# A change to a kernel

A Trainium2 kernel in Tile. Each change is traced through the code before it is run; then its result is given, and at the end why.

## The inputs

From the reference program:

~~~python
kernel_name = 'mk_gnn_preln_d1_gnn_r8_08bc4e'
_drawn_inputs = setup_inputs
def setup_inputs(seed: int=0):
    np.random.seed(seed)
    _w = jnp.asarray
    def _rec_inputs():
        import jax
        import jax.numpy as jnp
        _gk = jax.random.key(seed)
        x = -0.0003713 + 1 * jax.random.normal(jax.random.fold_in(_gk, 1), (12500, 128), jnp.float32)
        _s = jax.random.randint(jax.random.fold_in(_gk, 2), (200000,), 0, 12500, jnp.int32)
        _d = jax.random.randint(jax.random.fold_in(_gk, 3), (200000,), 0, 12500, jnp.int32)
        _loop = jnp.arange(12500, dtype=jnp.int32)
        src = jnp.concatenate([_s, _d, _loop])
        dst = jnp.concatenate([_d, _s, _loop])
        _o = jnp.argsort(dst, stable=True)
        src = src[_o]
        dst = dst[_o]
        edge_attr_48 = -4.21973e-05 + 0.999841 * jax.random.normal(jax.random.fold_in(_gk, 12), (412500, 48), jnp.float32)
        return (x, src, dst, edge_attr_48)
    x, src, dst, edge_attr_48 = _rec_inputs()
    def _L0_gnn_setup():
        import jax, jax.numpy as jnp
        import numpy as np
        N_NODES = 12500
        N_EDGES = 200000
        NODE_DIM = 128
        EDGE_DIM = 48
        GLOBAL_DIM = 64
        N_GRAPHS = 64
        HIDDEN = 256
        key = jax.random.key(seed)
        ks = jax.random.split(key, 9)
        nodes = jax.random.normal(ks[0], (N_NODES, NODE_DIM), dtype=jnp.float32)
        edges = jax.random.normal(ks[1], (N_EDGES, EDGE_DIM), dtype=jnp.float32)
        edge_index = jax.random.randint(ks[2], (2, N_EDGES), 0, N_NODES, dtype=jnp.int64)
        batch = jnp.sort(jax.random.randint(ks[3], (N_NODES,), 0, N_GRAPHS, dtype=jnp.int64))
        graph_globals = jax.random.normal(ks[4], (N_GRAPHS, GLOBAL_DIM), dtype=jnp.float32)
        in_dim = NODE_DIM + EDGE_DIM + GLOBAL_DIM
        s1 = 1.0 / np.sqrt(in_dim)
        s2 = 1.0 / np.sqrt(HIDDEN)
        W1 = jax.random.uniform(ks[5], (in_dim, HIDDEN), minval=-s1, maxval=s1, dtype=jnp.float32)
        b1 = jax.random.uniform(ks[6], (HIDDEN,), minval=-s1, maxval=s1, dtype=jnp.float32)
        W2 = jax.random.uniform(ks[7], (HIDDEN, NODE_DIM), minval=-s2, maxval=s2, dtype=jnp.float32)
        b2 = jax.random.uniform(ks[8], (NODE_DIM,), minval=-s2, maxval=s2, dtype=jnp.float32)
        return {'nodes': nodes, 'edges': edges, 'edge_index': edge_index, 'batch': batch, 'graph_globals': graph_globals, 'W1': W1, 'b1': b1, 'W2': W2, 'b2': b2}
    _L0_gnn_all = _L0_gnn_setup()
    _L0_gnn_in = {k: v for k, v in _L0_gnn_all.items() if k in ('graph_globals', 'W1', 'b1', 'W2', 'b2')}
    del _L0_gnn_all
    return {'x': x, 'src': src, 'dst': dst, 'edge_attr_48': edge_attr_48, 'L0_gnn_graph_globals': _L0_gnn_in['graph_globals'], 'L0_gnn_W1': _L0_gnn_in['W1'], 'L0_gnn_b1': _L0_gnn_in['b1'], 'L0_gnn_W2': _L0_gnn_in['W2'], 'L0_gnn_b2': _L0_gnn_in['b2']}
def setup_inputs(seed=0):
    import zlib
    import numpy as np
    out = dict(_drawn_inputs(seed))
    spreads = {}
    factors = {'L0_gnn_b1': 4.149}
    for name, (base, spread) in spreads.items():
        noise = np.random.default_rng([zlib.crc32(name.encode()), seed]).standard_normal(out[name].shape)
        drawn = base * np.exp(spread * noise) if base else spread * noise
        out[name] = jnp.asarray(drawn.astype(out[name].dtype))
    for name, factor in factors.items():
        out[name] = (out[name] * factor).astype(out[name].dtype)
    return out
~~~

## The kernel

This version passes the check below.

~~~python
from contextlib import ExitStack
import concourse.bass as bass
import concourse.tile as tile
from concourse import mybir
from concourse.bass import ds
from concourse._compat import with_exitstack
F32 = mybir.dt.float32
I32 = mybir.dt.int32
AF = mybir.ActivationFunctionType
OP = mybir.AluOpType
AX = mybir.AxisListType
DVE = mybir.EngineType.DVE
PSUM = bass.MemoryType.PSUM
P = 128
EPS = 1e-5
@with_exitstack
def kernel_body(
    ctx: ExitStack,
    tc: tile.TileContext,
    x: bass.AP,
    dst: bass.AP,
    edge_attr: bass.AP,
    graph_globals: bass.AP,
    W1: bass.AP,
    b1: bass.AP,
    W2: bass.AP,
    b2: bass.AP,
    out: bass.AP,
):
    nc = tc.nc
    N, D = x.shape
    E, DE = edge_attr.shape
    G = graph_globals.shape[1]
    H = W1.shape[1]
    NH = H // P
    HI = 64
    K2 = HI + DE
    T = 6
    CE = P * T
    CG = 3
    GE = CG * CE
    W = 32
    BEFORE, STEP = 40, 24
    WG = STEP * (CG - 1) + W
    NCH = E // CE
    NGF = NCH // CG
    TAIL = E - NCH * CE
    assert NCH % CG == 0 and TAIL % T == 0 and 0 < TAIL
    TP = TAIL // T
    NG = NGF + 1
    PER = 11
    SPAN = GE * N * PER // E
    EACH = -(-SPAN // PER)
    NGP = -(-NG // PER) * PER
    HALF = GE * N // (2 * E)
    SLACK = 47
    def centre(g):
        return SPAN * (g // PER) + EACH * (g % PER) + HALF
    def low(g):
        return max(0, min(N - 1, centre(g) - SLACK))
    def high(g):
        return max(0, min(N - 1, centre(g) + SLACK))
    blocks = []
    n0 = 0
    if N % (4 * P):
        assert N % (4 * P) % 2 == 0 and N % (4 * P) <= 2 * P
        blocks.append((0, N % (4 * P) // 2, 2))
        n0 = N % (4 * P)
    while n0 < N:
        r = 4 if N - n0 > 4 * P else 2
        blocks.append((n0, P, r))
        n0 += r * P
    NBL = len(blocks)
    NS = NG // 2
    assert NG % 2 == 0
    ready = [max(g for g in range(NG) if low(g) - BEFORE < a + m * r) // 2 for a, m, r in blocks]
    parts = [(0, 30)]
    while parts[-1][0] + parts[-1][1] < NCH:
        c0 = parts[-1][0] + parts[-1][1]
        parts.append((c0, min(126, NCH - c0)))
    const = ctx.enter_context(tc.tile_pool(name="const", bufs=1))
    rel = const.tile([P, NCH, T], F32)
    relt = const.tile([P, T], F32)
    aggT = const.tile([DE, N + BEFORE + HI], F32)
    at_i = const.tile([1, NGP], I32)
    bad = const.tile([1, 1], I32)
    ident = const.tile([P, P], F32)
    iota = const.tile([P, HI], F32)
    ones = const.tile([P, 1], F32)
    eps = const.tile([P, 1], F32)
    over = const.tile([P, 1], F32)
    w1h = const.tile([D, H], F32)
    w1a = const.tile([P, H], F32)
    w1u = const.tile([G, H], F32)
    w2 = const.tile([P, NH, D], F32)
    b1_sb = const.tile([P, NH], F32)
    u = const.tile([G, 1], F32)
    b2_sb = const.tile([P, D], F32)
    bias = const.tile([P, NH], F32)
    def load_edges(e, c0, n):
        nc.sync.dma_start(
            e[:, :n], edge_attr[c0 * CE:(c0 + n) * CE].rearrange("(c p t) d -> p c (t d)", p=P, t=T))
    def load_tail(e):
        nc.sync.dma_start(e[:TP, 0], edge_attr[NCH * CE:E].rearrange("(p t) d -> p (t d)", t=T))
    def rows_of(ap, a, m, r):
        return ap[a:a + m * r].rearrange("(p r) d -> p (r d)", r=r)
    def by_rows(m):
        k = m - m % 16
        return [(0, k)] + ([(k, m)] if k < m else [])
    fast = ExitStack()
    with fast:
        ep = fast.enter_context(tc.tile_pool(name="edges", bufs=14))
        ohp = fast.enter_context(tc.tile_pool(name="oh", bufs=4))
        dp = fast.enter_context(tc.tile_pool(name="dst", bufs=2))
        xp = fast.enter_context(tc.tile_pool(name="x", bufs=4))
        mp = fast.enter_context(tc.tile_pool(name="mlp", bufs=2))
        ps_agg = fast.enter_context(tc.tile_pool(name="ps_agg", bufs=1, space=PSUM))
        ps_t = fast.enter_context(tc.tile_pool(name="ps_t", bufs=1, space=PSUM))
        ps_h = fast.enter_context(tc.tile_pool(name="ps_h", bufs=2, space=PSUM))
        ps_o = fast.enter_context(tc.tile_pool(name="ps_o", bufs=1, space=PSUM))
        one = fast.enter_context(tc.tile_pool(name="once", bufs=1))
        NACC = 4
        acc = [ps_agg.tile([P, 512], F32, name=f"ps{i}") for i in range(NACC)]
        NCK = 2 * len(parts) + 2
        chk = one.tile([P, NCK + 1], F32)
        offrow = one.tile([1, 126], F32)
        off = one.tile([126, 1], F32)
        mids = one.tile([1, NGP], I32)
        cen = one.tile([1, NGP], F32)
        dev = one.tile([1, NGP], F32)
        devc = one.tile([1, NGP], F32)
        edges, onehots, xs, scale, shift, xbs, ht, hids, pos, outs = ({} for _ in range(10))
        banks, dsts, reps = {}, {}, {}
        def load_dst(i):
            c0, rows = parts[i]
            di = dp.tile([126, CE], I32, name="di")
            md = dp.tile([126, 1], I32, name="md")
            with nc.allow_non_contiguous_dma(reason="one number a row"):
                nc.sync.dma_start(
                    md[:rows],
                    dst[c0 * CE:(c0 + rows) * CE].rearrange("(g e) -> g e", e=GE)[:, GE // 2:GE // 2 + 1]
                    .to_broadcast([rows // CG, CG]))
            nc.sync.dma_start(di[:rows], dst[c0 * CE:(c0 + rows) * CE].rearrange("(c e) -> c e", e=CE))
            dsts[i] = di, md
        def shift_dst(i):
            c0, rows = parts[i]
            di, md = dsts[i]
            sub = dp.tile([126, 1], F32, name="sub")
            nc.vector.tensor_tensor(sub[:rows], md[:rows], off[:rows], OP.add)
            df = dp.tile([126, CE], F32, name="df")
            nc.vector.tensor_scalar(df[:rows], di[:rows], sub[:rows], None, OP.subtract)
            dsts[i] = df
        def spread_dst(i, h):
            c0, rows = parts[i]
            dv = dsts[i].rearrange("c (p t) -> c t p", t=T)
            pt = ps_t.tile([P, 512], F32, name="pt")
            for t in range(3):
                nc.tensor.transpose(pt[:, t * rows:(t + 1) * rows], dv[:rows, 3 * h + t, :], ident[:rows, :rows])
            nc.scalar.copy(
                rel[:, c0:c0 + rows, 3 * h:3 * h + 3].rearrange("p c t -> p t c"),
                pt[:, :3 * rows].rearrange("p (t c) -> p t c", t=3))
        def outside(v, n, m, col):
            sc = mp.tile([P, CE], F32, name="sc")
            nc.scalar.activation(sc[:n, :m], v, AF.Relu, scale=-1.0, accum_out=chk[:n, col:col + 1])
            nc.scalar.activation(sc[:n, :m], v, AF.Relu, bias=over[:n], accum_out=chk[:n, col + 1:col + 2])
        def check_dst(i):
            rows = parts[i][1]
            outside(dsts[i][:rows], rows, CE, 2 * i)
        def load(g):
            e = ep.tile([P, CG, T * DE], F32, name="e")
            if g < NGF:
                load_edges(e, g * CG, CG)
            else:
                load_tail(e)
            edges[g] = e
        def onehot(s):
            oh = ohp.tile([P, 2, CG * T, W], F32, name="oh")
            n = 2 * CG if 2 * s + 1 < NGF else CG
            def compare(to, k, m, r):
                nc.vector.tensor_tensor(
                    to, iota[:k, None, :W].to_broadcast([k, m, W]), r[:, :, None].to_broadcast([k, m, W]), OP.is_equal)
            compare(oh.rearrange("p g n w -> p (g n) w")[:, :n * T], P, n * T,
                    rel[:, 2 * s * CG:2 * s * CG + n, :].rearrange("p c t -> p (c t)"))
            if n == CG:
                compare(oh[:TP, 1, :T], TP, T, relt[:TP])
            onehots[s] = oh
        def aggregate(s):
            es, oh, ps = (edges.pop(2 * s), edges.pop(2 * s + 1)), onehots.pop(s), acc[s % NACC]
            for i in range(CG * T):
                c, t = i // T, i % T
                for h in range(2):
                    if 2 * s + h < NGF:
                        k, at, last = P, STEP * c, CG * T
                    else:
                        k, at, last = TP, STEP, T
                    if i < last:
                        nc.tensor.matmul(
                            ps[HI * h:HI * h + DE, at:at + W], es[h][:k, c, t * DE:(t + 1) * DE], oh[:k, h, i, :],
                            start=(i == 0), stop=(i == last - 1), skip_group_check=True)
        def add(s):
            for h in range(2):
                g = 2 * s + h
                _, v = nc.values_load_multi_w_load_instructions(
                    at_i[0:1, g:g + 1], engines=[DVE], min_val=low(g), max_val=high(g),
                    skip_runtime_bounds_check_because="clamped to these on the chip")
                a, w = (0, WG) if g < NGF else (STEP, W)
                to = aggT[:DE, ds(v[0] + a, w)]
                nc.vector.tensor_tensor(to, to, acc[s % NACC][HI * h:HI * h + DE, a:a + w], OP.add)
        def load_x(j):
            a, m, r = blocks[j]
            xt = xp.tile([P, 4, D], F32, name="xt")
            xv = xt.rearrange("p r d -> p (r d)")[:, :r * D]
            for p0, p1 in by_rows(m):
                nc.sync.dma_start(xv[p0:p1], rows_of(x, a + p0 * r, p1 - p0, r))
            xs[j] = xt
        def stats(j):
            a, m, r = blocks[j]
            st = mp.tile([P, 4, 6], F32, name="st")
            mv = mp.tile([P, 4, 2], F32, name="mv")
            for q in range(r):
                nc.vector.bn_stats(st[:m, q, :], xs[j][:m, q, :])
            for q in range(r):
                nc.vector.bn_aggr(mv[:m, q, :], st[:m, q, :])
            scale[j] = st, mv
        def root(j):
            a, m, r = blocks[j]
            st, mv = scale[j]
            sc = mp.tile([P, 4], F32, name="sc4")
            nc.scalar.activation(sc[:m, :r], mv[:m, :r, 1], AF.Sqrt, bias=eps[:m])
            scale[j] = sc, mv
        def factors(j):
            a, m, r = blocks[j]
            sc, mv = scale[j]
            sh = mp.tile([P, 4], F32, name="sh4")
            nc.vector.reciprocal(sc[:m, :r], sc[:m, :r])
            nc.vector.scalar_tensor_tensor(sh[:m, :r], mv[:m, :r, 0], -1.0, sc[:m, :r], OP.mult, OP.mult)
            scale[j], shift[j] = sc, sh
        def plus_b2(j):
            a, m, r = blocks[j]
            xb = mp.tile([P, 4, D], F32, name="xb", bufs=4)
            nc.gpsimd.tensor_tensor(xb[:m, :r], xs[j][:m, :r], b2_sb[:m, None, :].to_broadcast([m, r, D]), OP.add)
            xbs[j] = xb
        def normal(j):
            a, m, r = blocks[j]
            xn = mp.tile([P, 4, D], F32, name="xn")
            for q in range(r):
                nc.scalar.activation(xn[:m, q], xs[j][:m, q], AF.Relu,
                                     bias=shift[j][:m, q:q + 1], scale=scale[j][:m, q:q + 1])
            ht[j] = xn
        def turn(j):
            a, m, r = blocks[j]
            pt = ps_t.tile([P, 512], F32, name="pt")
            for q in range(r):
                nc.tensor.transpose(pt[:, q * m:(q + 1) * m], ht[j][:m, q], ident[:m, :m])
            ht[j] = pt
        def keep(j):
            a, m, r = blocks[j]
            hT = mp.tile([P, 4 * P], F32, name="hT")
            nc.scalar.copy(hT[:, :m * r].rearrange("d (p r) -> d r p", r=r),
                           ht[j][:, :m * r].rearrange("d (r p) -> d r p", r=r))
            ht[j] = hT
        def bank(j, h):
            n = blocks[j][1] * blocks[j][2]
            small = n <= 256
            if h == 0 or not small:
                banks[j] = ps_h.tile([P, 512], F32, name="ph")
            return n, small, banks[j][:, 256 * h * small:256 * h * small + n]
        def first_h(j):
            for h in range(NH):
                n, small, ph = bank(j, h)
                nc.tensor.matmul(ph, w1h[:, h * P:(h + 1) * P], ht[j][:, :n], start=(h == 0 or not small),
                                 stop=False, skip_group_check=True)
                hids[j, h] = ph
        def repeat(j):
            a, m, r = blocks[j]
            rp = mp.tile([P, 4 * P], F32, name="rp")
            nc.scalar.copy(rp[HI:K2, :m * r], aggT[:DE, BEFORE + a:BEFORE + a + m * r])
            reps[j] = rp
        def first_a(j):
            a, m, r = blocks[j]
            n = m * r
            two = j in reps
            for q in range(0, n, 256):
                w = min(256, n - q)
                for h in range(NH):
                    if h and two:
                        nc.tensor.matmul(hids[j, h][:, q:q + w], w1a[HI:K2, h * P:(h + 1) * P], reps[j][HI:K2, q:q + w],
                                         start=False, stop=True, skip_group_check=True)
                    else:
                        c = BEFORE + a + q
                        nc.tensor.matmul(hids[j, h][:, q:q + w], w1a[:DE, h * P:(h + 1) * P], aggT[:DE, c:c + w],
                                         start=False, stop=True, skip_group_check=True)
        def relu(j):
            a, m, r = blocks[j]
            hids[j] = mp.tile([P, NH, 4, P], F32, name="hid")
            for h in range(NH):
                nc.scalar.activation(hids[j][:, h, :r, :m], hids.pop((j, h)).rearrange("h (p r) -> h r p", r=r),
                                     AF.Relu, bias=bias[:, h:h + 1])
        def second(j):
            a, m, r = blocks[j]
            pos[j] = ps_o.tile([P, 4, D], F32, name="po")
            for q in range(r):
                for h in range(NH):
                    nc.tensor.matmul(pos[j][:m, q], hids[j][:, h, q, :m], w2[:, h], start=(h == 0), stop=(h == NH - 1))
        def result(j):
            a, m, r = blocks[j]
            ot = mp.tile([P, 4, D], F32, name="ot", bufs=3)
            nc.vector.tensor_tensor(ot[:m, :r], pos[j][:m, :r], xbs[j][:m, :r], OP.add)
            outs[j] = ot
        def store(j):
            a, m, r = blocks[j]
            ov = outs[j].rearrange("p r d -> p (r d)")[:, :r * D]
            for p0, p1 in by_rows(m):
                nc.sync.dma_start(rows_of(out, a + p0 * r, p1 - p0, r), ov[p0:p1])
        def load_weights():
            nc.gpsimd.dma_start(w1h, W1[0:D])
            nc.gpsimd.dma_start(w1a[0:DE], W1[D:D + DE])
            nc.gpsimd.dma_start(w1a[HI:K2], W1[D:D + DE])
            nc.gpsimd.dma_start(w1u, W1[D + DE:D + DE + G])
            with nc.allow_non_contiguous_dma(reason="a few hundred numbers, once"):
                nc.gpsimd.dma_start(b1_sb, b1.rearrange("(a p) -> p a", p=P))
                nc.gpsimd.dma_start(u, graph_globals[0:1].rearrange("a g -> g a"))
            nc.gpsimd.dma_start(w2, W2.rearrange("(a p) d -> p a d", p=P))
            nc.gpsimd.dma_start(b2_sb, b2[None, :].to_broadcast([P, D]))
        def bias_of_globals():
            pb = ps_o.tile([P, 4, D], F32, name="po")
            pv = pb.rearrange("p r d -> p (r d)")
            for h in range(NH):
                nc.tensor.matmul(pv[:, h:h + 1], w1u[:, h * P:(h + 1) * P], u, start=True, stop=True)
            nc.vector.tensor_tensor(bias, pv[:, :NH], b1_sb, OP.add)
        def places():
            mf = one.tile([1, NGP], F32)
            nc.vector.tensor_copy(mf, mids)
            nc.vector.tensor_tensor(dev, mf, cen, OP.subtract)
            nc.vector.tensor_scalar(devc, dev, float(-SLACK), float(SLACK), OP.max, OP.min)
            nc.vector.tensor_tensor(mf, devc, cen, OP.add)
            nc.vector.tensor_scalar(at_i, mf, 0.0, float(N - 1), OP.max, OP.min)
        def deviation():
            nc.vector.tensor_tensor(dev, dev, devc, OP.subtract)
            nc.vector.tensor_tensor(devc, dev, dev, OP.mult)
            nc.vector.tensor_reduce(chk[0:1, NCK:NCK + 1], devc[:, :NG], AX.X, OP.max)
        def tail_dst():
            di = one.tile([P, T], I32)
            md = one.tile([P, 1], I32)
            ta = NCH * CE
            with nc.allow_non_contiguous_dma(reason="84 numbers, once"):
                nc.sync.dma_start(di[:TP], dst[ta:E].rearrange("(p t) -> p t", t=T))
                nc.sync.dma_start(md[:TP], dst[None, ta + TAIL // 2:ta + TAIL // 2 + 1].to_broadcast([TP, 1]))
            sub = one.tile([P, 1], F32)
            nc.vector.tensor_scalar(sub[:TP], md[:TP], float(STEP - BEFORE), None, OP.add)
            nc.vector.tensor_scalar(relt[:TP], di[:TP], sub[:TP], None, OP.subtract)
            outside(relt[:TP], TP, T, 2 * len(parts))
        def verdict():
            worst = one.tile([P, 1], F32)
            nc.vector.tensor_reduce(worst, chk, AX.X, OP.max)
            pw = ps_o.tile([P, 4, D], F32, name="po")
            pv = pw.rearrange("p r d -> p (r d)")
            nc.tensor.matmul(pv[0:1, :1], worst, ones, start=True, stop=True)
            nc.vector.tensor_scalar(bad, pv[0:1, :1], 0.0, 1.0, OP.max, OP.min)
        AHEAD = 10
        EARLY = 2
        with tc.manual_schedule():
            load_dst(0)
            nc.gpsimd.memset(mids, 0)
            with nc.allow_non_contiguous_dma(reason="a number a group, once"):
                nc.scalar.dma_start(
                    mids[:, :NGF],
                    dst[:NGF * GE].rearrange("(a g e) -> a g e", a=1, e=GE)[:, :, GE // 2])
                nc.scalar.dma_start(
                    mids[:, NGF:NG], dst[None, NCH * CE + TAIL // 2:NCH * CE + TAIL // 2 + 1])
            nc.gpsimd.iota(offrow, pattern=[[0, 42], [STEP, CG]], base=-BEFORE, channel_multiplier=0,
                           allow_small_or_imprecise_dtypes=True)
            nc.gpsimd.memset(ones, 1.0)
            nc.gpsimd.memset(ident, 0.0)
            nc.gpsimd.affine_select(out=ident, in_=ident, compare_op=OP.not_equal, fill=1.0, base=0,
                                    pattern=[[-1, P]], channel_multiplier=1)
            nc.gpsimd.iota(iota, pattern=[[1, HI]], base=0, channel_multiplier=0,
                           allow_small_or_imprecise_dtypes=True)
            nc.gpsimd.iota(cen, pattern=[[SPAN, NGP // PER], [EACH, PER]], base=HALF, channel_multiplier=0,
                           allow_small_or_imprecise_dtypes=True)
            ZN = 16
            zw = -(-aggT.shape[1] // ZN)
            def zero(i):
                nc.gpsimd.memset(aggT[:, i * zw:min((i + 1) * zw, aggT.shape[1])], 0.0)
            zero(0)
            nc.gpsimd.memset(eps, EPS)
            nc.gpsimd.memset(over, float(1 - W))
            nc.gpsimd.memset(chk, 0.0)
            warm = one.tile([P, 1], F32)
            nc.scalar.activation(warm, eps, AF.Sqrt, bias=eps)
            for ps in acc:
                nc.vector.memset(ps[:, :WG], 0.0)
            po = ps_o.tile([P, 4, D], F32, name="po")
            pv = po.rearrange("p r d -> p (r d)")
            nc.tensor.matmul(pv[:126, :1], offrow, ones[0:1], start=True, stop=True)
            nc.vector.tensor_copy(off, pv[:126, :1])
            for g in range(2):
                load(g)
            shift_dst(0)
            spread_dst(0, 0)
            spread_dst(0, 1)
            load_x(0)
            load_dst(1)
            for g in range(2, AHEAD):
                load(g)
            onehot(0)
            places()
            for g in range(1, EARLY):
                onehot(g)
            load_weights()
            check_dst(0)
            todo = {}
            def at_step(g, f, *a):
                todo.setdefault(g, []).append((f, a))
            start = [r + 2 for r in ready]
            start[0] += 2
            at_step(start[0] - 1, bias_of_globals)
            at_step(2, deviation)
            for i in range(1, len(parts)):
                need = parts[i][0] // (2 * CG)
                s0 = max(1, need - 7)
                if i > 1:
                    at_step(max(1, need - 15), load_dst, i)
                at_step(s0, shift_dst, i)
                at_step(s0 + 1, spread_dst, i, 0)
                at_step(s0 + 1, spread_dst, i, 1)
                at_step(s0 + 2, check_dst, i)
            at_step(NS - 20, tail_dst)
            at_step(NS - 10, verdict)
            for i in range(1, ZN):
                at_step(max(1, (11 * i - 10) // 2), zero, i)
            for j in range(NBL):
                s = start[j]
                last = NBL - j if j >= NBL - 2 else 0
                n = max(0, s - 8) if not last else start[NBL - 3] - 5 + last % 2
                if j:
                    at_step(max(0, n - 4), load_x, j)
                at_step(n, stats, j)
                at_step(n + 1, root, j)
                at_step(n + 1, factors, j)
                at_step(n + 2, normal, j)
                at_step(n + 2, plus_b2, j)
                if not last:
                    at_step(s - 1, turn, j)
                    at_step(s - 1, keep, j)
                    if blocks[j][2] == 4:
                        at_step(s, repeat, j)
                    at_step(s, first_h, j)
                    at_step(s, first_a, j)
                    at_step(s, relu, j)
                    at_step(s + 1, second, j)
                    at_step(s + 2, result, j)
                    at_step(s + 3, store, j)
            x1, x2 = NBL - 2, NBL - 1
            for g, f, j in ((NS - 3, turn, x1), (NS - 3, keep, x1), (NS - 1, turn, x2), (NS - 1, keep, x2),
                            (NS - 1, first_h, x1), (NS - 1, first_h, x2),
                            (NS, first_a, x1), (NS, relu, x1), (NS + 1, first_a, x2), (NS + 1, relu, x2),
                            (NS + 1, second, x1), (NS + 1, result, x1), (NS + 1, store, x1),
                            (NS + 1, second, x2), (NS + 1, result, x2), (NS + 1, store, x2)):
                at_step(g, f, j)
            for s in range(max(todo) + 1):
                for g in (2 * s + AHEAD, 2 * s + AHEAD + 1):
                    if g < NG:
                        load(g)
                for f, a in todo.get(s, []):
                    f(*a)
                if s < NS:
                    aggregate(s)
                if 0 < s <= NS:
                    add(s - 1)
                if s + EARLY < NS:
                    onehot(s + EARLY)
    isbad = nc.values_load(bad[0:1, 0:1], min_val=0, max_val=1,
                           skip_runtime_bounds_check_because="clamped to 0..1 on the chip")
    with tc.If(isbad >= 1):
        WA = HI
        BA = 100
        assert N % BA == 0
        with tc.tile_pool(name="any", bufs=1) as ap, tc.tile_pool(
            name="ps_any", bufs=1, space=PSUM
        ) as pp:
            lo_row = ap.tile([1, NCH + 1], I32, name="lo_row")
            hi_row = ap.tile([1, NCH + 1], I32, name="hi_row")
            nc.gpsimd.memset(aggT, 0.0)
            def limits(df, rows, c0):
                sp = ap.tile([P, 2], F32, name="sp")
                nc.vector.tensor_reduce(sp[:rows, 0:1], df, AX.X, OP.min)
                nc.vector.tensor_reduce(sp[:rows, 1:2], df, AX.X, OP.max)
                nc.vector.tensor_scalar(sp[:rows], sp[:rows], 0.0, float(N - 1), OP.max, OP.min)
                for s, row in ((0, lo_row), (1, hi_row)):
                    pr = pp.tile([1, P], F32, name="pr")
                    nc.tensor.transpose(pr[:, :rows], sp[:rows, s:s + 1], ident[:rows, :rows])
                    nc.vector.tensor_copy(row[:, c0:c0 + rows], pr[:, :rows])
                return sp
            for c0 in range(0, NCH, P):
                rows = min(P, NCH - c0)
                di = ap.tile([P, CE], I32, name="di2")
                nc.sync.dma_start(di[:rows], dst[c0 * CE:(c0 + rows) * CE].rearrange("(c e) -> c e", e=CE))
                df = ap.tile([P, CE], F32, name="df2")
                nc.vector.tensor_copy(df[:rows], di[:rows])
                sp = limits(df[:rows], rows, c0)
                nc.vector.tensor_scalar(df[:rows], df[:rows], sp[:rows, 0:1], None, OP.subtract)
                dv = df.rearrange("c (p t) -> c t p", t=T)
                for t in range(T):
                    pt = pp.tile([P, P], F32, name="pt2")
                    nc.tensor.transpose(pt[:, :rows], dv[:rows, t, :], ident[:rows, :rows])
                    nc.scalar.copy(rel[:, c0:c0 + rows, t], pt[:, :rows])
            ta = NCH * CE
            d1 = ap.tile([1, TAIL], I32, name="d1")
            nc.sync.dma_start(d1, dst[None, ta:E])
            f1 = ap.tile([1, TAIL], F32, name="f1")
            nc.vector.tensor_copy(f1, d1)
            sp = limits(f1, 1, NCH)
            nc.vector.tensor_scalar(f1, f1, sp[0:1, 0:1], None, OP.subtract)
            for t in range(T):
                pt = pp.tile([P, P], F32, name="pt2")
                nc.tensor.transpose(pt[:TP, :1], f1.rearrange("c (p t) -> c t p", t=T)[:, t, :], ident[:1, :1])
                nc.scalar.copy(relt[:TP, t:t + 1], pt[:TP, :1])
            def windows(e, r_view, c, k):
                lo, hi = [nc.values_load(row[0:1, c], min_val=0, max_val=N - 1,
                                         skip_runtime_bounds_check_because="clamped to 0..N-1 on the chip")
                          for row in (lo_row, hi_row)]
                r = ap.tile([P, T], F32, name="r")
                nc.vector.tensor_scalar(r[:k], r_view, float(WA), None, OP.add)
                with tc.For_i(lo, hi + 1, WA) as at:
                    at = nc.s_assert_within(at, 0, N - 1, skip_runtime_bounds_check_because="at most hi")
                    nc.vector.tensor_scalar(r[:k], r[:k], float(-WA), None, OP.add)
                    oh = ap.tile([P, T, WA], F32, name="oh2")
                    nc.vector.tensor_tensor(oh[:k], iota[:k, None, :].to_broadcast([k, T, WA]),
                                            r[:k, :, None].to_broadcast([k, T, WA]), OP.is_equal)
                    ps = pp.tile([DE, WA], F32, name="ps2")
                    for t in range(T):
                        nc.tensor.matmul(ps, e[:k, t * DE:(t + 1) * DE], oh[:k, t, :],
                                         start=(t == 0), stop=(t == T - 1))
                    to = aggT[:DE, ds(at + BEFORE, WA)]
                    nc.vector.tensor_tensor(to, to, ps, OP.add)
            with tc.For_i(0, NCH, 1) as c:
                e = ap.tile([P, T * DE], F32, name="e2")
                nc.sync.dma_start(e, edge_attr[ds(c * CE, CE)].rearrange("(p t) d -> p (t d)", t=T))
                windows(e, rel[:, ds(c, 1), :].rearrange("p c t -> p (c t)"), ds(c, 1), P)
            e = ap.tile([P, 1, T * DE], F32, name="e3")
            load_tail(e)
            windows(e[:, 0], relt[:TP], slice(NCH, NCH + 1), TP)
            with tc.For_i(0, N, BA) as a:
                xt = ap.tile([P, D], F32, name="xt2")
                nc.sync.dma_start(xt[:BA], x[ds(a, BA)])
                st = ap.tile([P, 6], F32, name="st2")
                mv = ap.tile([P, 2], F32, name="mv2")
                sc = ap.tile([P, 1], F32, name="sc2")
                sh = ap.tile([P, 1], F32, name="sh2")
                nc.vector.bn_stats(st[:BA], xt[:BA])
                nc.vector.bn_aggr(mv[:BA], st[:BA])
                nc.scalar.activation(sc[:BA], mv[:BA, 1:2], AF.Sqrt, bias=eps[:BA])
                nc.vector.reciprocal(sc[:BA], sc[:BA])
                nc.vector.scalar_tensor_tensor(sh[:BA], mv[:BA, 0:1], -1.0, sc[:BA], OP.mult, OP.mult)
                xn = ap.tile([P, D], F32, name="xn2")
                nc.scalar.activation(xn[:BA], xt[:BA], AF.Relu, bias=sh[:BA], scale=sc[:BA])
                pt = pp.tile([P, P], F32, name="pt2")
                nc.tensor.transpose(pt[:, :BA], xn[:BA], ident[:BA, :BA])
                hT = ap.tile([P, BA], F32, name="hT2")
                nc.scalar.copy(hT, pt[:, :BA])
                ag = ap.tile([P, BA], F32, name="ag2")
                nc.vector.tensor_copy(ag[:DE], aggT[:, ds(a + BEFORE, BA)])
                hid = ap.tile([P, NH, BA], F32, name="hid2")
                for h in range(NH):
                    ph = pp.tile([P, BA], F32, name="ph2")
                    nc.tensor.matmul(ph, w1h[:, h * P:(h + 1) * P], hT, start=True, stop=False)
                    nc.tensor.matmul(ph, w1a[:DE, h * P:(h + 1) * P], ag[:DE], start=False, stop=True)
                    nc.scalar.activation(hid[:, h], ph, AF.Relu, bias=bias[:, h:h + 1])
                po = pp.tile([P, D], F32, name="po2")
                for h in range(NH):
                    nc.tensor.matmul(po[:BA], hid[:, h], w2[:, h], start=(h == 0), stop=(h == NH - 1))
                ot = ap.tile([P, D], F32, name="ot2")
                nc.vector.tensor_tensor(ot[:BA], po[:BA], xt[:BA], OP.add)
                nc.vector.tensor_tensor(ot[:BA], ot[:BA], b2_sb[:BA], OP.add)
                nc.sync.dma_start(out[ds(a, BA)], ot[:BA])
_INS = ["x", "dst", "edge_attr_48", "L0_gnn_graph_globals", "L0_gnn_W1", "L0_gnn_b1", "L0_gnn_W2", "L0_gnn_b2"]
_OUTS = [((12500, 128), "float32")]
def kernel(**inputs):
    import numpy as _np
    import concourse.bacc as _bacc
    import concourse.tile as _tile
    from concourse import mybir as _mybir
    from concourse.bass_utils import run_bass_kernel_spmd as _run
    nc = _bacc.Bacc("TRN2", target_bir_lowering=False, num_devices=1)
    arrays, args = {}, []
    for name in _INS:
        a = _np.ascontiguousarray(inputs[name])
        arrays[f"in_{name}_dram"] = a
        args.append(nc.dram_tensor(f"in_{name}_dram", a.shape, _mybir.dt.from_np(a.dtype), kind="ExternalInput").ap())
    for i, (shape, dtype) in enumerate(_OUTS):
        dt = _mybir.dt.from_np(_np.dtype(dtype))
        args.append(nc.dram_tensor(f"out_{i}_dram", shape, dt, kind="ExternalOutput").ap())
    with _tile.TileContext(nc) as tc:
        kernel_body(tc, *args)
    r = _run(nc, [arrays], core_ids=[0])
    got = tuple(r.results[0][f"out_{i}_dram"] for i in range(len(_OUTS)))
    return got[0]
~~~

## The check

Each version is built for the chip and then run in the instruction-level simulator with its race detector on. The run must end, and the outputs must be finite and agree with the reference within bounds. A version can fail by a data race, a semaphore race, a deadlock, NaN or inf, wrong values, a read of memory that it has not written, or a refusal by the build. The simulator fills memory that was never written with NaN and refuses most reads of bytes that still belong to an earlier tile. Tile gives a tile its slot at its first write; tiles of one tag take their slots in the order in which the code first writes them, while other ready work may be reordered; a deadlock over slots is found when the kernel is built.

## Change 1, to the kernel above

~~~diff
--- before.py
+++ after.py
@@ -131,16 +131,16 @@
         devc = one.tile([1, NGP], F32)
         edges, onehots, xs, scale, shift, xbs, ht, hids, pos, outs = ({} for _ in range(10))
         banks, dsts, reps = {}, {}, {}
-        def load_dst(i):
+        def load_dst(i, by):
             c0, rows = parts[i]
             di = dp.tile([126, CE], I32, name="di")
             md = dp.tile([126, 1], I32, name="md")
+            nc.sync.dma_start(di[:rows], dst[c0 * CE:(c0 + rows) * CE].rearrange("(c e) -> c e", e=CE))
             with nc.allow_non_contiguous_dma(reason="one number a row"):
-                nc.sync.dma_start(
+                by.dma_start(
                     md[:rows],
                     dst[c0 * CE:(c0 + rows) * CE].rearrange("(g e) -> g e", e=GE)[:, GE // 2:GE // 2 + 1]
                     .to_broadcast([rows // CG, CG]))
-            nc.sync.dma_start(di[:rows], dst[c0 * CE:(c0 + rows) * CE].rearrange("(c e) -> c e", e=CE))
             dsts[i] = di, md
         def shift_dst(i):
             c0, rows = parts[i]
@@ -153,7 +153,8 @@
         def spread_dst(i, h):
             c0, rows = parts[i]
             dv = dsts[i].rearrange("c (p t) -> c t p", t=T)
-            pt = ps_t.tile([P, 512], F32, name="pt")
+            pool, name = (ps_o, "po") if h and not i else (ps_t, "pt")
+            pt = pool.tile([P, 512], F32, name=name)
             for t in range(3):
                 nc.tensor.transpose(pt[:, t * rows:(t + 1) * rows], dv[:rows, 3 * h + t, :], ident[:rows, :rows])
             nc.scalar.copy(
@@ -184,9 +185,9 @@
             if n == CG:
                 compare(oh[:TP, 1, :T], TP, T, relt[:TP])
             onehots[s] = oh
-        def aggregate(s):
-            es, oh, ps = (edges.pop(2 * s), edges.pop(2 * s + 1)), onehots.pop(s), acc[s % NACC]
-            for i in range(CG * T):
+        def aggregate(s, part):
+            es, oh, ps = (edges[2 * s], edges[2 * s + 1]), onehots[s], acc[s % NACC]
+            for i in range(part * CG * T // 2, (part + 1) * CG * T // 2):
                 c, t = i // T, i % T
                 for h in range(2):
                     if 2 * s + h < NGF:
@@ -298,7 +299,7 @@
                                      AF.Relu, bias=bias[:, h:h + 1])
         def second(j):
             a, m, r = blocks[j]
-            pos[j] = ps_o.tile([P, 4, D], F32, name="po")
+            pos[j] = ps_o.tile([P, 512], F32, name="po").rearrange("p (r d) -> p r d", r=4)
             for q in range(r):
                 for h in range(NH):
                     nc.tensor.matmul(pos[j][:m, q], hids[j][:, h, q, :m], w2[:, h], start=(h == 0), stop=(h == NH - 1))
@@ -323,8 +324,7 @@
             nc.gpsimd.dma_start(w2, W2.rearrange("(a p) d -> p a d", p=P))
             nc.gpsimd.dma_start(b2_sb, b2[None, :].to_broadcast([P, D]))
         def bias_of_globals():
-            pb = ps_o.tile([P, 4, D], F32, name="po")
-            pv = pb.rearrange("p r d -> p (r d)")
+            pv = ps_o.tile([P, 512], F32, name="po")
             for h in range(NH):
                 nc.tensor.matmul(pv[:, h:h + 1], w1u[:, h * P:(h + 1) * P], u, start=True, stop=True)
             nc.vector.tensor_tensor(bias, pv[:, :NH], b1_sb, OP.add)
@@ -353,14 +353,13 @@
         def verdict():
             worst = one.tile([P, 1], F32)
             nc.vector.tensor_reduce(worst, chk, AX.X, OP.max)
-            pw = ps_o.tile([P, 4, D], F32, name="po")
-            pv = pw.rearrange("p r d -> p (r d)")
+            pv = ps_o.tile([P, 512], F32, name="po")
             nc.tensor.matmul(pv[0:1, :1], worst, ones, start=True, stop=True)
             nc.vector.tensor_scalar(bad, pv[0:1, :1], 0.0, 1.0, OP.max, OP.min)
         AHEAD = 10
         EARLY = 2
         with tc.manual_schedule():
-            load_dst(0)
+            load_dst(0, nc.scalar)
             nc.gpsimd.memset(mids, 0)
             with nc.allow_non_contiguous_dma(reason="a number a group, once"):
                 nc.scalar.dma_start(
@@ -390,82 +389,89 @@
             nc.scalar.activation(warm, eps, AF.Sqrt, bias=eps)
             for ps in acc:
                 nc.vector.memset(ps[:, :WG], 0.0)
-            po = ps_o.tile([P, 4, D], F32, name="po")
-            pv = po.rearrange("p r d -> p (r d)")
+            pv = ps_o.tile([P, 512], F32, name="po")
             nc.tensor.matmul(pv[:126, :1], offrow, ones[0:1], start=True, stop=True)
             nc.vector.tensor_copy(off, pv[:126, :1])
-            for g in range(2):
-                load(g)
             shift_dst(0)
             spread_dst(0, 0)
             spread_dst(0, 1)
+            for g in range(4):
+                load(g)
             load_x(0)
-            load_dst(1)
-            for g in range(2, AHEAD):
+            for g in range(4, 6):
                 load(g)
-            onehot(0)
+            load_dst(1, nc.sync)
+            for g in range(6, 8):
+                load(g)
+            load_x(1)
+            for g in range(8, AHEAD):
+                load(g)
+            for s in range(EARLY):
+                onehot(s)
             places()
-            for g in range(1, EARLY):
-                onehot(g)
             load_weights()
             check_dst(0)
             todo = {}
-            def at_step(g, f, *a):
-                todo.setdefault(g, []).append((f, a))
+            def at_half(h, f, *a):
+                todo.setdefault(h, []).append((f, a))
             start = [r + 2 for r in ready]
-            start[0] += 2
-            at_step(start[0] - 1, bias_of_globals)
-            at_step(2, deviation)
+            start[0] += 1
+            at_half(2 * start[0] - 1, bias_of_globals)
+            at_half(5, deviation)
             for i in range(1, len(parts)):
                 need = parts[i][0] // (2 * CG)
-                s0 = max(1, need - 7)
+                s0 = 2 * max(2, need - 7)
                 if i > 1:
-                    at_step(max(1, need - 15), load_dst, i)
-                at_step(s0, shift_dst, i)
-                at_step(s0 + 1, spread_dst, i, 0)
-                at_step(s0 + 1, spread_dst, i, 1)
-                at_step(s0 + 2, check_dst, i)
-            at_step(NS - 20, tail_dst)
-            at_step(NS - 10, verdict)
+                    at_half(2 * max(1, need - 15), load_dst, i, nc.sync)
+                at_half(s0, shift_dst, i)
+                at_half(s0 + 1, spread_dst, i, 0)
+                at_half(s0 + 2, spread_dst, i, 1)
+                at_half(s0 + 3, check_dst, i)
+            at_half(2 * NS - 40, tail_dst)
+            at_half(2 * NS - 20, verdict)
             for i in range(1, ZN):
-                at_step(max(1, (11 * i - 10) // 2), zero, i)
+                at_half(max(4, 11 * i - 10), zero, i)
             for j in range(NBL):
-                s = start[j]
+                s = 2 * start[j]
                 last = NBL - j if j >= NBL - 2 else 0
-                n = max(0, s - 8) if not last else start[NBL - 3] - 5 + last % 2
-                if j:
-                    at_step(max(0, n - 4), load_x, j)
-                at_step(n, stats, j)
-                at_step(n + 1, root, j)
-                at_step(n + 1, factors, j)
-                at_step(n + 2, normal, j)
-                at_step(n + 2, plus_b2, j)
+                n = s - (6, 8)[j] if j < 2 else s - 12
+                if last:
+                    n = 2 * start[NBL - 3] - 10 + 2 * (last % 2)
+                if j > 1:
+                    at_half(max(0, n - 10), load_x, j)
+                at_half(n, stats, j)
+                at_half(n + 2, root, j)
+                at_half(n + 3, factors, j)
+                at_half(n + 4, normal, j)
+                at_half(n + 4, plus_b2, j)
                 if not last:
-                    at_step(s - 1, turn, j)
-                    at_step(s - 1, keep, j)
+                    t = 2 * start[j - 1] + 5 if j else s - 1
+                    at_half(t, turn, j)
+                    at_half(t, keep, j)
                     if blocks[j][2] == 4:
-                        at_step(s, repeat, j)
-                    at_step(s, first_h, j)
-                    at_step(s, first_a, j)
-                    at_step(s, relu, j)
-                    at_step(s + 1, second, j)
-                    at_step(s + 2, result, j)
-                    at_step(s + 3, store, j)
-            x1, x2 = NBL - 2, NBL - 1
-            for g, f, j in ((NS - 3, turn, x1), (NS - 3, keep, x1), (NS - 1, turn, x2), (NS - 1, keep, x2),
-                            (NS - 1, first_h, x1), (NS - 1, first_h, x2),
-                            (NS, first_a, x1), (NS, relu, x1), (NS + 1, first_a, x2), (NS + 1, relu, x2),
-                            (NS + 1, second, x1), (NS + 1, result, x1), (NS + 1, store, x1),
-                            (NS + 1, second, x2), (NS + 1, result, x2), (NS + 1, store, x2)):
-                at_step(g, f, j)
-            for s in range(max(todo) + 1):
+                        at_half(s, repeat, j)
+                    at_half(s, first_h, j)
+                    at_half(s, first_a, j)
+                    at_half(s, relu, j)
+                    at_half(s + 3, second, j)
+                    at_half(s + 6, result, j)
+                    at_half(s + 7, store, j)
+            x1, x2, h = NBL - 2, NBL - 1, 2 * NS
+            for g, f, j in ((h - 5, turn, x1), (h - 5, keep, x1), (h - 2, turn, x2), (h - 2, keep, x2),
+                            (h - 1, first_h, x1), (h - 1, first_h, x2),
+                            (h, first_a, x1), (h, relu, x1), (h + 2, first_a, x2), (h + 2, relu, x2),
+                            (h + 2, second, x1), (h + 2, result, x1), (h + 2, store, x1),
+                            (h + 2, second, x2), (h + 2, result, x2), (h + 2, store, x2)):
+                at_half(g, f, j)
+            for s in range(max(todo) // 2 + 1):
                 for g in (2 * s + AHEAD, 2 * s + AHEAD + 1):
                     if g < NG:
                         load(g)
-                for f, a in todo.get(s, []):
-                    f(*a)
-                if s < NS:
-                    aggregate(s)
+                for part in range(2):
+                    for f, a in todo.get(2 * s + part, []):
+                        f(*a)
+                    if s < NS:
+                        aggregate(s, part)
                 if 0 < s <= NS:
                     add(s - 1)
                 if s + EARLY < NS:
~~~

### Trace

1. The diff, hunk by hunk.
 - `load_dst(i, by)`: the `di` load goes first; `md` is issued from a chosen queue.
 - `spread_dst`: call (0, 1) takes a tile of tag "po" in `ps_o` (`bufs=1`).
 - `aggregate(s, part)`: nine of the 18 values of `i` per part; the dictionaries are no longer popped.
 - `second`, `bias_of_globals`, `verdict`, the `off` matmul: "po" becomes [P, 512].
 - Prologue: loads reordered, `load_x(1)` moved there, `places()` after both one-hots.
 - Schedule: steps become half steps; `turn`, `second`, `result`, `store`, `stats` and others move.

2. Constants. E = 412500 and CE = 768, so NCH = 537, TAIL = 84, NGF = 179, NG = 180, NS = 90. SPAN = 2304·12500·11/412500 = 768, EACH = 70, HALF = 34. `blocks` holds (0, 106, 2), 23 blocks of 4 rows and two of 2 rows, so NBL = 26. Block k ends at row 212 + 512k for k = 1..23. `parts` starts at chunks 0, 30, 156, 282, 408, 534.

3. `load_dst`. Does moving `md` to the ACT queue break anything? ACT issues hardware-generated DMAs, with no cast here (int32 to int32). `shift_dst` reads both tiles, and Tile places the waits. Each row count is a multiple of CG. Closed.

4. `spread_dst(0, 1)` in "po". The `off` tile is read by `tensor_copy(off, ...)` before this call, then 3·30 = 90 columns are written and copied by ACT. PSUM totals 4 + 1 + 2 + 1 = 8 banks, as before. The next user, `bias_of_globals`, comes at half 7. Closed.

5. `aggregate` halves: part 0 runs i = 0..8, part 1 runs 9..17. `start` falls at i = 0 and `stop` at 17; the tail half has T = 6, so it ends inside part 0. The clear of the has_written bits applies to the bank and the quadrants written, as the Trainium skill states in its PSUM page; h = 0 writes partitions 0–47 and h = 1 writes 64–111, in different quadrants. No other group lands in that bank between the parts. Does leaving the tiles in the dictionaries hold their slots? `xs` is never popped either, and 26 blocks rotate through four slots. Live `e` tiles at step s are 2s..2s+11, twelve of 14.

6. `zero(i)` against `add`. zw = 788. `zero(1)` runs at half 4; column 788 is first reachable when centre + 127 > 788, which is g = 10 counting whole columns, or g = 9 at 664 + 127 = 791. So `add(4)` in step 5 is the first user. `zero(15)` is at half 155, and column 11820 needs g near 167. Order holds.

7. `spread_dst` against `onehot`. Part 1: shift at half 4, spreads at 5 and 6 (step 3, part 0). `onehot(5)`, the first reader of chunk 30, is called at the end of step 3. Part 5: spreads at 165 and 166; `onehot(89)` comes in step 87. Closed.

8. `first_a` still sits at half 2·start, with `start` = ready + 2, so every `add` up to `ready` precedes it. For block 0, start = 4 and ready = 1. The final blocks: `first_a` 24 at half 180 follows `add(88)` of step 89, and 25 at half 182 follows `add(89)` of step 90.

9. `xn`, two slots, at the end. start[23] = 88, so `normal(23)` is at 168, `normal(24)` at 170, `normal(25)` at 172, while `turn(23)` is at 2·84 + 5 = 173. `normal(25)` needs the slot that `turn(23)` frees. Is that a cycle? `normal(25)` waits on ACT; PE reaches `turn(23)` needing only `normal(23)`, a `pt` freed by copies at 165–166, and the earlier `aggregate(86, 0)`, none of it behind `normal(25)`. No cycle.

10. Other two-slot tags. `mv` 25 at 168 follows `factors(23)` at 167. `sc4` 25 at 170 follows `normal(23)` at 168. `hT` 25 at 178 follows `first_h(23)` at 176. `hid` 25 at 182 follows `second(23)` at 179. All in order.

11. The single "po" slot. A block holds it from `second` at 2·start + 3 to `result` at 2·start + 6, where before it was one step to the next. Does another user fall inside such an interval? `verdict` is at `2 * NS - 20` = half 160. Block 20 ends at row 10452; `ready` takes the largest g with centre(g) < 10452 + 87 = 10539. centre(150) = 768·13 + 70·7 + 34 = 10508 qualifies and centre(151) = 10578 does not. So ready = 75, start = 77, `second(20)` is at half 157 and `result(20)` at half 160: the same half as `verdict`.

12. Order inside half 160. `at_half(2 * NS - 20, verdict)` is registered before the loop over `j`, and `todo` lists run in registration order. So `verdict` is emitted before `result(20)`.

13. Following `verdict`: its matmul into "po" needs the slot held by `pos[20]`, which is free only after `result(20)`, a `nc.vector.tensor_tensor`. Next comes `nc.vector.tensor_scalar(bad, pv[0:1, :1], ...)`, which needs that matmul. Both are Vector instructions, and under `tc.manual_schedule()` the `bad` instruction stands ahead of `result(20)`. The engine's queue is strict FIFO, so the cycle is: `bad` waits for the PE matmul, the matmul waits for the slot, the slot waits for `result(20)`, and that stands behind `bad`.

14. Was this crossing in the earlier schedule? There `second(20)` was at step 78, `result(20)` at 79 and `verdict` at 80, with the next `second(21)` at 81. The slot was free, so the passing version gives no cover.

15. `bias_of_globals` at half 7 precedes `second(0)` at 11. Consecutive blocks start at least 6 halves apart, so `second(j+1)` comes no earlier than s + 9, after `result(j)` at s + 6. Only `verdict` crosses.

16. Weighing. Everything else traced closes. The cycle over the lone "po" slot depends only on shapes, and it arises on every run if manual scheduling keeps code order on the Vector engine; only a scheduler moving `result(20)` ahead would escape it. The forecast is a slot deadlock, most likely found while building.

Verdict before the run: it deadlocks (chance of passing: 8 in 100).

### Result

The version deadlocked.

~~~text
DeadlockException: Deadlock detected!
Tile xb_5895 (needed by I-5896, InstTensorTensor from kernel.py::242) is waiting for a slot of tag 'xb' (without tag= or offset=, a tile's tag is its name) of pool 'mlp' (bufs=4); all of that tag's slots are held by xb_5080, xb_5276, xb_5555, xb_5833.
Tile po_5532 (needed by I-5533, InstMatmult from kernel.py::357) is waiting for a slot of tag 'po' (without tag= or offset=, a tile's tag is its name) of pool 'ps_o' (bufs=1); all of that tag's slots are held by po_5425.
If the tiles on a line above must be live at the same time, raise bufs= for their tag or give some of them another tag.
  line 600, in kernel: with _tile.TileContext(nc) as tc:
~~~

## Trying a fix

Steps 11 to 13 found it. po_5532, from line 357, is the tile of `verdict`; po_5425, which holds the slot, is `pos[20]`, awaiting `result(20)`. xb_5895 is block 24's tile: its four holders belong to blocks 20 to 23, so it waits on `result(20)` too.

~~~diff
--- before.py
+++ after.py
@@ -429,5 +429,5 @@
                 at_half(s0 + 3, check_dst, i)
             at_half(2 * NS - 40, tail_dst)
-            at_half(2 * NS - 20, verdict)
+            at_half(2 * NS - 12, verdict)
             for i in range(1, ZN):
                 at_half(max(4, 11 * i - 10), zero, i)
~~~

Half 168 lies between `result(21)` at 166 and `second(22)` at 171, so "po" is free and `xb` can rotate. It also follows `check_dst(5)` at 167, whose columns `verdict` at 160 read too early. The new risk is that those last three chunks now count towards `bad`; their windows should fit, since the passing version aggregates them through the same ones. The tight `xn` rotation at 172 was traced without a cycle, so passing is likely. Chance of passing: 88 in 100.

The patched version passed the check.

The run confirms that with `verdict` at half 168 the build gets past the slot cycle and the check passes; the patched version was not run on a chip. The fault is cured, and all that is given up is that `bad` is computed eight halves later. The earlier gap in cover, `check_dst(5)` after `verdict`, is closed by the order in the code; the run does not show that bad indices there would set `bad`.

## Why change 1 failed

The rule that decides the case: a slot is reused only after its holder's last accessor. It comes from the message and from the releases that Tile generates per tile. With one slot, any other user of tag `po` emitted between `second` and `result` of a block must wait for an instruction that the code writes later, and a cycle follows where that instruction stands behind the user's own on one engine.

In the original kernel the schedule protected these lines: `result(20)` came at step 79, `verdict` at step 80 and `second(21)` at step 81. At half 168 the patched version has such a gap again.

On a chip. The build stops while the instructions are being ordered, so no program exists and nothing reaches a chip.

The trace in hindsight. The forecast was right, and steps 11 to 13 decided it. Recounting gives 75, 77, 157 and 160 again.

Step 6 has one false alternative, "g = 10 counting whole columns": centre(9) is 664, so the last column it can reach is 790, which is past 788, and g = 9 is first. Its conclusion, `add(4)` in step 5, stands.

Step 15's spacing is false for the last blocks: `start` is 88, 90 and 91 for blocks 23 to 25, so the last two start only 4 and 2 halves after their predecessors. `second(24)` is at half 182, the same half as `result(23)`, and `second(25)` shares that half with `result(24)`. Its conclusion that only `verdict` crosses stands, because in both pairs the `result` is registered before the next `second`. For the same last two blocks the interval of step 11, from half 2·start + 3 to half 2·start + 6, is false: `second` and `result` of blocks 24 and 25 are all at half 182.

Step 13 rests on manual scheduling keeping code order, which step 16 marks as a condition; the result supports it. The trace did not foresee the `xb` line.

The trace also passed over a gap in cover that is older than the change: `check_dst(5)` is at half 167, after `verdict` at 160, and before the change at step 84, after step 80. In the version before the change, its columns of `chk` still held the zeros of the memset when `verdict` read them. The patched version reads them after they are written.

To carry over. When a schedule is refined and the interval in which a tile holds its slot grows, place every other user of that tag on the same time line, and for equal times check registration order. Where more tiles are live than the tag has slots, see whether the last use that frees a slot stands behind an instruction that waits for it.
